# A change to a kernel

A Trainium2 kernel in Tile. Each change is traced through the code before it is run; then its result is given, and at the end why.

## The inputs

From the reference program:

~~~python
kernel_name = 'mk_recurrent_d1_jaxref_r8_9c4b99'
~~~

The reference program's inputs, by name, type and shape:

~~~text
L0_attn_u: float32 [2, 1024, 512]
L0_attn_Lambda_ri: float32 [64, 2]
L0_attn_p_ri: float32 [64, 2]
L0_attn_q_ri: float32 [64, 2]
L0_attn_Vc_ri: float32 [64, 64, 2]
L0_attn_Ct_ri: float32 [1, 64, 2]
L0_attn_Bp: float32 [64, 1]
L0_attn_D: float32 [1]
L0_attn_log_step: float32 [1]
L0_ffn_w1: float32 [1376, 512]
L0_ffn_w3: float32 [1376, 512]
L0_ffn_w2: float32 [512, 1376]
L0_ffn_lora_A1: float32 [16, 512]
L0_ffn_lora_B1: float32 [1376, 16]
L0_ffn_lora_A3: float32 [16, 512]
L0_ffn_lora_B3: float32 [1376, 16]
L0_ffn_lora_A2: float32 [16, 1376]
L0_ffn_lora_B2: float32 [512, 16]
~~~

## The kernel

This version passes the check below. Parts that the changes do not touch are left out, as marked.

~~~python
# ... lines 1 to 3 stand in the diff
import concourse.bass as bass
import concourse.tile as tile
from concourse import mybir
from concourse.masks import make_identity, make_upper_triangular
from concourse._compat import with_exitstack
F32 = mybir.dt.float32
I32 = mybir.dt.int32
AF = mybir.ActivationFunctionType
ALU = mybir.AluOpType
P = 128
DIM = 512
NDC = DIM // P
NST = 64
HID = 1376
NHC = (HID + P - 1) // P
R = 16
LORA_SCALE = 32.0 / 16.0
EPS = 1e-5
TB = 512
NTT = TB // P
NPAIR = NHC // 2
LAST = 2 * NPAIR
LASTR = HID - LAST * P
HALF = DIM // 2
JW = 2 * P
LSPLIT = 6 * P
A_AT = {1: 0, 2: 1, 3: 6, 4: 2, 5: 3, 6: 4, 7: 5}
B_AT = {1: 0, 2: 1, 3: 2, 4: 6, 5: 3, 6: 4, 7: 5}
PLACES = ((1, 0), (6, 3), (7, 5), (5, 6), (2, 8), (3, 9), (4, 11))
def newton_rsqrt(nc, pool, v, shape):
# ... lines 34 to 38 left out
    for _ in range(3):
        nc.vector.tensor_tensor(t, y, y, ALU.mult)
        nc.vector.scalar_tensor_tensor(t, t, -0.5, v, ALU.mult, ALU.mult)
        nc.vector.scalar_tensor_tensor(y, t, 1.5, y, ALU.add, ALU.mult)
    return y
def exp_neg(nc, pool, x, times):
    magic = 1.5 * 2.0**23
    n = pool.tile([P, 1], F32, tag="ex_n", name="ex_n")
    nx = pool.tile([P, 1], F32, tag="ex_x", name="ex_x")
    r = pool.tile([P, 1], F32, tag="ex_r", name="ex_r")
# ... lines 49 to 69 stand in the diff
    ctx: ExitStack,
    tc: tile.TileContext,
    x: bass.AP,
    s4_par: bass.AP,
    vcT: bass.AP,
    bp: bass.AP,
    w1T: bass.AP,
    w3T: bass.AP,
# ... lines 78 to 82 left out
    a2: bass.AP,
    b2T: bass.AP,
    half_row: bass.AP,
    half_col: bass.AP,
    dft: bass.AP,
    out: bass.AP,
):
    nc = tc.nc
# ... lines 91 to 97 stand in the diff
        tc.tile_pool(name="dram", bufs=1, space=bass.MemoryType.DRAM)
    )
    small = ctx.enter_context(tc.tile_pool(name="small", bufs=2))
    psum = ctx.enter_context(
        tc.tile_pool(name="psum", bufs=1, space=bass.MemoryType.PSUM)
    )
    banks = {"x": 2, "y": 2, "w": 2, "aux": 2}
    def bank(tag):
        return psum.tile([P, 512], F32, tag=tag, name=tag, bufs=banks[tag])
    def aux():
        return bank("aux")
# ... lines 109 to 111 left out
    ident = const.tile([P, P], F32, name="ident")
    tri = const.tile([P, P], F32, name="tri")
    conv = const.tile([P, DIM], F32, name="conv")
    xpool = ctx.enter_context(tc.tile_pool(name="xpool", bufs=1))
    wpool = ctx.enter_context(tc.tile_pool(name="wpool", bufs=2))
    xr = xpool.tile([P, 3, NSB, 2, TB], F32, name="xr")
# ... lines 118 to 120 left out
    upool = up.enter_context(tc.tile_pool(name="upool", bufs=1))
    xt = upool.tile([P, 4, NSB, 2, TB], F32, name="xt")
    t_in = {
        i: tinpool.tile([P, 7, TB], F32, name=f"t_in{i}") for i in (6, 7, 4)
    }
    b12 = [
        upool.tile([P, 2, TB], F32, tag=tag, name=f"b12_{sb}")
        for sb, tag in enumerate(("u3_one", "u3_three"))
# ... lines 129 to 213 stand in the diff
            return t_in[j][:, n, :]
        s, k = {1: (0, 0), 2: (0, 1), 5: (1, 0), 3: (1, 1)}[j]
        return (xr[:, n] if n < 3 else xt[:, n - 3])[:, s, k, :]
    lora = {}
    def load_lora(srcs, queue):
        lora["d"] = const.tile([P, DIM], F32, tag="lo_d", name="lo_d")
        lora["h"] = const.tile([P, LSPLIT], F32, tag="lo_h", name="lo_h")
        for half, (lo, hi) in enumerate(((0, LSPLIT), (LSPLIT, HID))):
            for i, (d, h) in enumerate(srcs):
                rows = slice(32 * (len(srcs) * half + i), 32 * (len(srcs) * half + i) + R)
                queue.dma_start(out=lora["d"][rows, :], in_=d)
                queue.dma_start(out=lora["h"][rows, : hi - lo], in_=h[:, lo:hi])
    def lora_factors(group, n, lo, width):
        half = int(lo >= LSPLIT)
        rows = slice(32 * (n * half + group), 32 * (n * half + group) + R)
        lo -= half * LSPLIT
        return lora["d"][rows, :], lora["h"][rows, lo : lo + width]
    def lora_product(ps, v, dc, lo, n, start=True):
# ... lines 232 to 240 left out
    def merge(to, ps):
        nc.vector.scalar_tensor_tensor(to, ps, LORA_SCALE, to, mult, add)
    def load_pair(c):
        w = wpool.tile([P, 8, 2, 2, P], F32, tag="w", name="w")
        for v, src in enumerate((w1T, w3T)):
            for half in range(2):
                slot = (1, 2, 0, 3)[2 * v + half]
                rows = src[half * HALF : (half + 1) * HALF, 2 * c * P : 2 * (c + 1) * P]
                nc.sync.dma_start(
                    out=w[:, slot].rearrange("p k m h -> p k (m h)"),
                    in_=rows.rearrange("(k p) h -> p k h", p=P),
                )
        return w
    def merge_pair(c, w, half, tag="aux"):
        ps = [bank(tag), bank(tag)]
        for k in range(2):
            for v in range(2):
# ... lines 258 to 273 stand in the diff
        s[j] = upool.tile([P, 7, P], F32, tag=f"s{j}", name=f"s{j}")
        first, second, op = {
            1: (a21, a22, add),
            2: (s.get(5), a11, sub),
            3: (a11, a21, sub),
            4: (a12, s.get(6), sub),
        }[name]
        nc.vector.tensor_tensor(s[j], first, second, op)
    def weight_operand(w, s, i, j):
        n = A_AT[i]
        if j in (1, 2, 4):
            k, m = {1: (0, 0), 2: (1, 0), 4: (1, 1)}[j]
# ... lines 286 to 297 stand in the diff
            for v in range(2):
                lora_product(
# ... lines 300 to 309 stand in the diff
        nc.vector.tensor_tensor(s[:, 2], a11, a21, sub)
        nc.vector.tensor_tensor(s[:, 3], a12, s[:, 1], sub)
        return [a11, a12, a22, *(s[:, i] for i in range(4))]
    w2 = {}
    def load_w2():
        load_lora(((b2T, a2),), nc.sync)
        w2["a"] = wpool.tile([P, 8, DIM], F32, tag="w", name="w2_a")
        w2["b"] = const.tile([P, 3, DIM], F32, tag="w2b", name="w2_b")
# ... lines 318 to 324 left out
    def w2_chunk(fc):
        return w2["a"][:, fc] if fc < 8 else w2["b"][: P if fc < LAST else LASTR, fc - 8]
    def merge_down(fc):
        rows = P if fc < LAST else LASTR
        ps = aux()
        d, h = lora_factors(0, 1, fc * P, rows)
        nc.tensor.matmul(
            ps[:rows, :],
            lhsT=h,
            rhs=d,
# ... lines 335 to 376 stand in the diff
                pb[:, c : c + 1],
                lhsT=s4["vc"][:, c, :, :].rearrange("m h n -> m (h n)"),
                rhs=s4["bp"],
# ... lines 380 to 406 stand in the diff
                ps[:, lc * 8 : (lc + 1) * 8],
                lhsT=s4["res"][:, lc * P : (lc + 1) * P],
                rhs=s4["wv"].rearrange("p v c -> p (v c)"),
# ... lines 410 to 441 stand in the diff
            a_r, a_i = ar[:, lc : lc + 1], ai[:, lc : lc + 1]
# ... lines 443 to 450 stand in the diff
        plus, minus = aux(), aux()
        for t1 in range(NDC):
            terms = {0: [], 1: []}
            for lc in range(NDC):
                e_r, e_i = edft[:, 0, lc, :], edft[:, 1, lc, :]
                z_r, z_i = zr[:, lc, :], zi[:, lc, :]
                for sign, z, e in (
# ... lines 458 to 461 left out
                )[lc * t1 % 4]:
                    terms[sign].append((z, e))
            for sign, ps in enumerate((plus, minus)):
                for n, (z, e) in enumerate(terms[sign]):
                    nc.tensor.matmul(
                        ps[:, t1 * P : (t1 + 1) * P],
                        lhsT=z,
                        rhs=e,
# ... lines 470 to 481 stand in the diff
                ps,
                lhsT=lhsT,
                rhs=rhs,
                start=first and i == 0,
                stop=i == len(pairs) - 1,
                skip_group_check=True,
            )
    class Chain:
        def __init__(self, pairs, rows, keep, got):
            self.pairs, self.rows, self.keep, self.got = pairs, rows, keep, got
        def snapshot(self, o):
            t = self.keep(o)[: self.rows, :]
# ... lines 494 to 500 stand in the diff
            if i == 1:
                self.x = bank("x")[:rows, :]
            elif i == 7:
                self.y = bank("y")[:rows, :]
            to = self.w if i == 2 else self.y if i in (7, 4) else self.x
            product(to, self.pairs(i), i in (1, 7))
            if i == 1:
# ... lines 508 to 522 stand in the diff
                "j p t -> p j t"
            ),
            in_=g.rearrange("p (j t) -> p j t", j=NJ),
        )
    class Gate:
# ... lines 528 to 540 stand in the diff
        def pairs(i):
            n = B_AT[i]
            b = xr[:, n, sb] if n < 3 else xt[:, n - 3, sb]
# ... lines 544 to 551 stand in the diff
    def pair_chains(c, w, s, order):
        st = {}
        def at(name, o):
            key, n = (name + "_one", o - 11) if o < 20 else (name + "_three", o - 21)
            if key not in st:
                st[key] = upool.tile(
                    [P, 2, TB], F32, tag=key, name=key, bufs=2 if key == "ua_three" else 1
                )
            return st[key][:, n, :]
        def plus(o, to, a, b):
            (nc.vector if o < 20 else nc.gpsimd).tensor_tensor(to, a, b, add)
        def chain(j):
            gate = (
# ... lines 565 to 602 left out
    def conv_product(lhs, sb, tok):
        y = aux()
        for sc in range(NDC):
            nc.tensor.matmul(
                y[:, sc * P :],
                lhsT=lhs[sc // 2][:, sb, sc % 2, tok],
                rhs=conv[:, : DIM - sc * P],
                start=(sc == 0),
# ... lines 611 to 688 stand in the diff
                )
        else:
# ... lines 691 to 704 stand in the diff
            g_in[grp] = pool.tile([P, NHC, 2, JW], F32, tag="g2", name="g2", bufs=1)
        for lo in chunks:
            rows, hi = (P, lo + 2) if lo < LAST else (LASTR, NHC)
            nc.sync.dma_start(
                out=g_in[grp][:rows, lo:hi], in_=g_dram[grp, :rows, lo:hi]
            )
    def second_stage():
        tin.close()
        pool = second["pool"] = ctx.enter_context(
            tc.tile_pool(name="second", bufs=1, side="right", reuse_waits="tile")
        )
        b12 = second["b12"] = pool.tile([P, NSB, 2, TB], F32, name="b12_again")
# ... lines 717 to 720 left out
        wld = pool.tile([P, HALF], F32, name="wld")[:LASTR, :]
        pieces = ((w2["a"], 0, 4), (w2["b"], 4, 1))
        b11, b21, b12_, b22 = (
# ... lines 724 to 730 left out
        tw = [tw3[:, 0], tw3[:, 1], tw3[:, 2], tw1]
        cut = [[t[:, lo : lo + m] for _, lo, m in pieces] for t in tw]
        for to, one, other in (
            (0, b12_, b11),
            (1, b22, cut[0]),
# ... lines 736 to 743 stand in the diff
            [w2_chunk(k + 2 * c)[:, n * HALF : (n + 1) * HALF] for c in range(NPAIR)]
            for n in range(2)
            for k in range(2)
# ... lines 747 to 828 stand in the diff
    lp, lc, j = np.arange(P)[:, None], np.arange(NDC)[None, :], np.arange(P)
    l = 4 * lp + lc
    cos, sin = np.cos(np.pi * l / DIM), np.sin(np.pi * l / DIM)
    turn = 2.0 * np.pi * (l[:, :, None] * j % DIM) / DIM
    return {
        "half_row": np.concatenate([cos.T.ravel(), sin.T.ravel()])[None, :].astype(np.float32),
        "half_col": np.stack([cos, sin, cos / DIM, sin / DIM], axis=1).astype(np.float32),
        "dft": np.stack([np.cos(turn), np.sin(turn)], axis=1).astype(np.float32),
# ... lines 837 to 848 left out
    s4_par = np.concatenate(
        [
            np.concatenate([states, states], axis=0),
            np.broadcast_to(attn("log_step").reshape(1, 1), (P, 1)),
            np.broadcast_to(attn("D").reshape(1, 1), (P, 1)),
        ],
# ... lines 855 to 890 left out
~~~

## The check

Each version is built for the chip and then run in the instruction-level simulator with its race detector on. The run must end, and the outputs must be finite and agree with the reference within bounds. A version can fail by a data race, a semaphore race, a deadlock, NaN or inf, wrong values, a read of memory that it has not written, or a refusal by the build. The simulator fills memory that was never written with NaN and refuses most reads of bytes that still belong to an earlier tile. Tile gives a tile its slot at its first write; tiles of one tag take their slots in the order in which the code first writes them, while other ready work may be reordered; a deadlock over slots is found when the kernel is built.

## Change 1, to the kernel above

~~~diff
--- before.py
+++ after.py
@@ -1,3 +1,5 @@
+import heapq
+import itertools
 import math
 from collections import deque
 from contextlib import ExitStack
@@ -49,21 +51,31 @@
     p = pool.tile([P, 1], F32, tag="ex_p", name="ex_p")
     two_n = pool.tile([P, 1], I32, tag="ex_2n", name="ex_2n")
     nc.vector.tensor_scalar(nx, x, -1.0, None, ALU.mult)
+    yield
     nc.vector.tensor_scalar(n, nx, math.log2(math.e), magic, ALU.mult, ALU.add)
+    yield
     nc.vector.tensor_scalar(n, n, magic, None, ALU.subtract)
+    yield
     nc.vector.tensor_scalar(n, n, -126.0, 127.0, ALU.max, ALU.min)
+    yield
     nc.vector.scalar_tensor_tensor(r, n, -0.693359375, nx, ALU.mult, ALU.add)
+    yield
     nc.vector.scalar_tensor_tensor(r, n, 2.12194440e-4, r, ALU.mult, ALU.add)
+    yield
     nc.vector.tensor_scalar(
         p, r, 1.0 / math.factorial(8), 1.0 / math.factorial(7), ALU.mult, ALU.add
     )
+    yield
     for k in range(6, -1, -1):
         nc.vector.tensor_scalar(p, p, r, 1.0 / math.factorial(k), ALU.mult, ALU.add)
+        yield
     nc.vector.tensor_scalar(two_n, n, 127.0, 2.0**23, ALU.add, ALU.mult)
+    yield
     out = pool.tile([P, 1], F32, tag="ex_out", name="ex_out")
     nc.vector.scalar_tensor_tensor(
         out, p, times, two_n.bitcast(F32), ALU.mult, ALU.mult
     )
+    yield
     return out
 @with_exitstack
 def s4_gated_ffn(
@@ -91,7 +103,10 @@
     NB = x.shape[0] // TB
     NSB = NB // 2
     NJ = TB // JW
-    ctx.enter_context(tc.manual_schedule(engines={mybir.EngineType.PE}))
+    et = mybir.EngineType
+    ctx.enter_context(
+        tc.manual_schedule(engines={et.PE, et.DVE, et.Activation, et.Pool})
+    )
     add, sub, mult = ALU.add, ALU.subtract, ALU.mult
     const = ctx.enter_context(tc.tile_pool(name="const", bufs=1))
     dram = ctx.enter_context(
@@ -129,85 +144,89 @@
     ]
     def value(tag="s"):
         return upool.tile([P, TB], F32, tag=tag, name=tag, bufs={"s": 8, "c": 4}[tag])
-    last = {}
-    def late(*kinds):
-        stack = ExitStack()
-        for kind in kinds:
-            stack.enter_context(tc.issue_after(last[kind]))
-        return stack
+    events, now = [], [0.0]
+    def at(place, what):
+        heapq.heappush(events, (place, next(count), what))
+    def after(delay, what):
+        at(now[0] + delay, what)
+    count = itertools.count()
     def load_x(b):
+        room = (None, None, t_in[4], t_in[6])[b]
         tiles = []
         for tt in range(NTT):
-            t = value()
+            t = value() if room is None else room[:, tt, :]
             nc.sync.dma_start(out=t, in_=x[bass.ds(b * TB + tt * P, P), :])
             tiles.append(t)
         return tiles
-    def norm_parts(b, xt_in):
-        mv = small.tile([P, NTT, 2], F32, tag="mv", name="mv")
-        for tt in range(NTT):
+    norms = {}
+    def norm_stats(b, tiles):
+        if b not in norms:
+            norms[b] = small.tile([P, NTT, 2], F32, tag="mv", name="mv")
+        for tt in tiles:
             stats = small.tile([P, 6], F32, tag="stats", name="stats")
-            nc.vector.bn_stats(stats, xt_in[tt])
-            nc.vector.bn_aggr(mv[:, tt, :], stats)
+            nc.vector.bn_stats(stats, x_in[b][tt])
+            nc.vector.bn_aggr(norms[b][:, tt, :], stats)
+    def norm_root(b):
+        mv = norms[b]
         veps = small.tile([P, NTT], F32, tag="veps", name="veps")
         nc.vector.tensor_scalar(veps, mv[:, :, 1], EPS, None, add)
         rstd = newton_rsqrt(nc, small, veps, [P, NTT])
         shift = small.tile([P, NTT], F32, tag="shift", name="shift")
         nc.vector.scalar_tensor_tensor(shift, mv[:, :, 0], -1.0, rstd, mult, mult)
-        xn = []
-        for tt in range(NTT):
-            t = xt_in[tt]
+        norms[b] = (rstd, shift)
+    def normalize(b):
+        rstd, shift = norms[b]
+        for tt, t in enumerate(x_in[b]):
+            one = slice(tt, tt + 1)
             if tt % 2 == 0:
                 nc.scalar.activation(
-                    t, t, AF.Identity, bias=shift[:, tt : tt + 1], scale=rstd[:, tt : tt + 1]
+                    t, t, AF.Identity, bias=shift[:, one], scale=rstd[:, one]
                 )
             else:
-                nc.gpsimd.tensor_scalar(
-                    t, t, rstd[:, tt : tt + 1], shift[:, tt : tt + 1], mult, add
-                )
-            xn.append(t)
+                nc.gpsimd.tensor_scalar(t, t, rstd[:, one], shift[:, one], mult, add)
+    def transpose(b, tiles):
         sb, low = divmod(b, 2)
-        def part(tt):
+        for tt in tiles:
             ps = aux()
             for dc in range(NDC):
                 nc.tensor.transpose(
-                    ps[:, dc * P : (dc + 1) * P], xn[tt][:, dc * P : (dc + 1) * P], ident
+                    ps[:, dc * P : (dc + 1) * P],
+                    x_in[b][tt][:, dc * P : (dc + 1) * P],
+                    ident,
                 )
-            at = slice(tt * P, (tt + 1) * P)
+            at_ = slice(tt * P, (tt + 1) * P)
+            halves = ps.rearrange("p (c k t) -> p c k t", c=2, k=2)
             if low == 0:
-                nc.scalar.copy(
-                    xr[:, 0:2, sb, :, at], ps.rearrange("p (c k t) -> p c k t", c=2, k=2)
-                )
+                nc.scalar.copy(xr[:, 0:2, sb, :, at_], halves)
             else:
-                halves = ps.rearrange("p (c k t) -> p c k t", c=2, k=2)
-                nc.scalar.copy(b12[sb][:, :, at], halves[:, 0])
-                nc.scalar.copy(xr[:, 2, sb, :, at], halves[:, 1])
-        return [lambda tt=tt: part(tt) for tt in range(NTT)]
-    def outer_token_sums(sb):
+                nc.scalar.copy(b12[sb][:, :, at_], halves[:, 0])
+                nc.scalar.copy(xr[:, 2, sb, :, at_], halves[:, 1])
+    def outer_token_sum(sb, name):
         b11, b21, b22 = (xr[:, i, sb] for i in range(3))
         t = [xt[:, i, sb] for i in range(4)]
-        nc.vector.tensor_tensor(t[0], b12[sb], b11, sub)
-        nc.vector.tensor_tensor(t[1], b22, t[0], sub)
-        nc.vector.tensor_tensor(t[2], b22, b12[sb], sub)
-        nc.vector.tensor_tensor(t[3], b21, t[1], sub)
+        one, other = {
+            1: (b12[sb], b11),
+            2: (b22, t[0]),
+            3: (b22, b12[sb]),
+            4: (b21, t[1]),
+        }[name]
+        nc.vector.tensor_tensor(t[name - 1], one, other, sub)
     def spill():
         for sb in range(NSB):
             nc.sync.dma_start(out=b12_dram[:, sb], in_=b12[sb])
         nc.sync.dma_start(out=i12_dram, in_=xr[:, :, 1, 0, :])
-    def inner_token_sums(names):
-        for name in names:
-            for src, lo, n in ((xr, 0, 3), (xt, 3, 4)):
-                to = {i: t[:, lo : lo + n, :] for i, t in t_in.items()}
-                b11, b21, b12_, b22 = (
-                    src[:, :, s, k, :] for s in range(2) for k in range(2)
-                )
-                if name == 3:
-                    nc.vector.tensor_tensor(to[7], b22, b12_, sub)
-                elif name == 2:
-                    nc.vector.tensor_tensor(to[6], to[7], b11, add)
-                elif name == 4:
-                    nc.vector.tensor_tensor(to[4], b21, to[6], sub)
-                else:
-                    nc.vector.tensor_tensor(b12_, b12_, b11, sub)
+    def inner_token_sum(name, raw):
+        src, lo, n = (xr, 0, 3) if raw else (xt, 3, 4)
+        to = {i: t[:, lo : lo + n, :] for i, t in t_in.items()}
+        b11, b21, b12_, b22 = (src[:, :, s, k, :] for s in range(2) for k in range(2))
+        if name == 3:
+            nc.vector.tensor_tensor(to[7], b22, b12_, sub)
+        elif name == 2:
+            nc.vector.tensor_tensor(to[6], to[7], b11, add)
+        elif name == 4:
+            nc.vector.tensor_tensor(to[4], b21, to[6], sub)
+        else:
+            nc.vector.tensor_tensor(b12_, b12_, b11, sub)
     def token_operand(i, j):
         n = B_AT[i]
         if j in t_in:
@@ -258,16 +277,16 @@
                 n = slice(k * 2 * P, (k + 1) * 2 * P)
                 lora_product(ps[v][:, n], v, 2 * half + k, 2 * c * P, 2 * P, k == 0)
         for v in range(2):
-            slot = (1, 2, 0, 3)[2 * v + half]
-            merge(w[:, slot].rearrange("p k m h -> p (k m h)"), ps[v])
-    def outer_weight_sums(w):
+            to = w[:, (1, 2, 0, 3)[2 * v + half]].rearrange("p k m h -> p (k m h)")
+            after(1.6 + v, lambda to=to, v=v: merge(to, ps[v]))
+    def outer_weight_sums(w, names=(1, 2, 3, 4)):
         a21, a11, a12, a22, s1, s2, s3, s4_ = (
             w[:, i].rearrange("p k m h -> p (k m h)") for i in range(8)
         )
-        nc.vector.tensor_tensor(s1, a21, a22, add)
-        nc.vector.tensor_tensor(s2, s1, a11, sub)
-        nc.vector.tensor_tensor(s3, a11, a21, sub)
-        nc.vector.tensor_tensor(s4_, a12, s2, sub)
+        sums = {1: (s1, a21, a22, add), 2: (s2, s1, a11, sub), 3: (s3, a11, a21, sub)}
+        sums[4] = (s4_, a12, s2, sub)
+        for name in names:
+            nc.vector.tensor_tensor(*sums[name])
     def inner_weight_sum(w, s, name):
         a11, a12, a21, a22 = (w[:, 1:, k, m, :] for m in range(2) for k in range(2))
         j = {1: 5, 2: 6, 3: 7, 4: 3}[name]
@@ -286,12 +305,16 @@
             return w[:, 1 + n, k, m, :]
         return s[j][:, n, :]
     def load_last():
-        w = upool.tile([P, 2, NDC, LASTR], F32, tag="s3", name="w_last")
+        both = const.tile([P, 2, 2 * NDC * LASTR], F32, tag="w2b", name="last")
+        w, s = (
+            both[:, i].rearrange("p (a b h) -> p a b h", a=n, h=LASTR)
+            for i, n in enumerate((2, 4))
+        )
         for v, src in enumerate((w1T, w3T)):
             nc.sync.dma_start(
                 out=w[:, v], in_=src[:, LAST * P :].rearrange("(dc p) h -> p dc h", p=P)
             )
-        return w
+        return w, s
     def lora_last():
         ps = [bank("y"), bank("y")]
         for dc in range(NDC):
@@ -300,10 +323,9 @@
                     ps[v][:, dc * LASTR : (dc + 1) * LASTR], v, dc, LAST * P, LASTR
                 )
         return ps
-    def merge_last(w, ps):
+    def merge_last(w, s, ps):
         for v in range(2):
             merge(w[:, v].rearrange("p c h -> p (c h)"), ps[v][:, : NDC * LASTR])
-        s = upool.tile([P, 4, 2, LASTR], F32, tag="s7", name="s_last")
         a11, a12, a21, a22 = (w[:, v, 2 * k : 2 * k + 2] for v in range(2) for k in range(2))
         nc.vector.tensor_tensor(s[:, 0], a21, a22, add)
         nc.vector.tensor_tensor(s[:, 1], s[:, 0], a11, sub)
@@ -335,42 +357,55 @@
             start=True,
             stop=True,
         )
-        merge(w2_chunk(fc), ps[:rows, :])
+        after(1.6, lambda: merge(w2_chunk(fc), ps[:rows, :]))
     s4 = {}
     def s4_tile(shape, name, **kw):
         return upool.tile(shape, F32, name=name, **kw)
     def s4_loads():
         par = s4["par"] = s4_tile([P, 10], "par")
-        nc.gpsimd.dma_start(out=par, in_=s4_par)
+        nc.sync.dma_start(out=par, in_=s4_par)
         vc = s4["vc"] = s4_tile([NST, 2, 2, NST], "vc")
         for half in range(2):
-            nc.gpsimd.dma_start(out=vc[:, :, half, :], in_=vcT)
+            nc.sync.dma_start(out=vc[:, :, half, :], in_=vcT)
         bp_sb = s4["bp"] = s4_tile([NST, 1], "bp_sb")
-        nc.gpsimd.dma_start(out=bp_sb, in_=bp)
+        nc.sync.dma_start(out=bp_sb, in_=bp)
         hcol = s4["hcol"] = s4_tile([P, 4, NDC], "hcol")
-        nc.gpsimd.dma_start(out=hcol, in_=half_col)
+        nc.sync.dma_start(out=hcol, in_=half_col)
         s4["trig"] = const.tile([P, 3, DIM], F32, tag="w2b", name="trig")
-        nc.gpsimd.dma_start(
+        nc.sync.dma_start(
             out=s4["trig"][:, :2].rearrange("p a l -> p (a l)"),
             in_=half_row.to_broadcast([P, 2 * DIM]),
         )
+    def pause(n):
+        for _ in range(n):
+            yield
     def s4_resolvent():
         par, trig = s4["par"], s4["trig"]
         cos, sin, im = (trig[:, i, :] for i in range(3))
         lam_r, lam_i = par[:, 0:1], par[:, 1:2]
-        two_over_step = exp_neg(nc, upool, par[:, 8:9], 2.0)
+        two_over_step = yield from exp_neg(nc, upool, par[:, 8:9], 2.0)
         den = s4_tile([P, DIM], "den", tag="s4u")
         re, sq = cos, sin
         nc.vector.tensor_scalar(sq, sin, two_over_step, None, mult)
+        yield
         nc.vector.scalar_tensor_tensor(im, cos, lam_i, sq, mult, sub)
+        yield
         nc.vector.tensor_scalar(re, cos, lam_r, -1.0, mult, mult)
+        yield
         nc.vector.tensor_tensor(den, re, re, mult)
+        yield
         nc.vector.tensor_tensor(sq, im, im, mult)
+        yield
         nc.vector.tensor_tensor(den, den, sq, add)
-        nc.vector.reciprocal(den, den)
+        yield
+        for n in range(NDC):
+            nc.vector.reciprocal(den[:, n * P : (n + 1) * P], den[:, n * P : (n + 1) * P])
+            yield
         res = den
         nc.vector.tensor_tensor(res[:NST, :], re[:NST, :], den[:NST, :], mult)
+        yield
         nc.vector.tensor_tensor(res[NST:, :], im[NST:, :], den[NST:, :], mult)
+        yield
         pb = aux()
         for c in range(2):
             nc.tensor.matmul(
@@ -380,27 +415,38 @@
                 start=True,
                 stop=True,
             )
+        yield from pause(3)
         y = s4_tile([P, 2, 2], "y")
         nc.vector.tensor_copy(y[:, :, 0], pb[:, 0:2])
+        yield
         nc.vector.tensor_copy(y[:, :, 1], par[:, 6:8])
+        yield
         v = s4_tile([P, 2, 2, 2], "v4")
         tmp = s4_tile([P, 2], "vtmp")
         for i in range(2):
             xr_, xi = par[:, 2 + 2 * i : 3 + 2 * i], par[:, 3 + 2 * i : 4 + 2 * i]
             nc.vector.tensor_scalar(tmp, y[:, 1, :], xi, None, mult)
+            yield
             nc.vector.scalar_tensor_tensor(v[:, i, :, 0], y[:, 0, :], xr_, tmp, mult, add)
+            yield
             nc.vector.tensor_scalar(tmp, y[:, 0, :], xi, None, mult)
+            yield
             nc.vector.scalar_tensor_tensor(v[:, i, :, 1], y[:, 1, :], xr_, tmp, mult, sub)
+            yield
         v4 = v.rearrange("p a b c -> p (a b) c")
         wv = s4_tile([P, 4, 2], "wv")
         nc.vector.tensor_copy(wv[:NST], v4[:NST])
+        yield
         nc.vector.tensor_scalar(wv[NST:, :, 0], v4[NST:, :, 1], -1.0, None, mult)
+        yield
         nc.vector.tensor_copy(wv[NST:, :, 1], v4[NST:, :, 0])
+        yield
         s4["res"], s4["wv"] = res, wv
+        yield from pause(8)
     def s4_roots():
         hcol = s4["hcol"]
         edft = s4["edft"] = const.tile([P, 3, NDC, P], F32, tag="w2b", name="edft")
-        nc.gpsimd.dma_start(out=edft[:, :2], in_=dft)
+        nc.sync.dma_start(out=edft[:, :2], in_=dft)
         ps = aux()
         for lc in range(NDC):
             nc.tensor.matmul(
@@ -410,32 +456,39 @@
                 start=True,
                 stop=True,
             )
+        yield from pause(3)
         k = s4_tile([P, NDC, 8], "k")
         nc.vector.tensor_copy(k.rearrange("p c v -> p (c v)"), ps[:, : NDC * 8])
+        yield
         k00r, k00i, k01r, k01i, k10r, k10i, k11r, k11i = (k[:, :, i] for i in range(8))
         cos, sin, cos_l, sin_l = (hcol[:, i, :] for i in range(4))
         def op(name, a, b, o):
             t = s4_tile([P, NDC], name)
             nc.vector.tensor_tensor(t, a, b, o)
+            yield
             return t
         mul = mult
-        dr = op("dr", k11r, cos, mul)
+        dr = yield from op("dr", k11r, cos, mul)
         nc.vector.tensor_scalar(dr, dr, 1.0, None, add)
-        di = op("di", k11i, cos, mul)
-        nr = op("nr", k10r, cos, mul)
-        ni = op("ni", k10i, cos, mul)
-        d2 = op("d2", op("t0", dr, dr, mul), op("t1", di, di, mul), add)
+        yield
+        di = yield from op("di", k11i, cos, mul)
+        nr = yield from op("nr", k10r, cos, mul)
+        ni = yield from op("ni", k10i, cos, mul)
+        d2 = yield from op("d2", (yield from op("t0", dr, dr, mul)), (yield from op("t1", di, di, mul)), add)
         nc.vector.reciprocal(d2, d2)
-        qr = op("qr", op("t2", nr, dr, mul), op("t3", ni, di, mul), add)
-        qi = op("qi", op("t4", ni, dr, mul), op("t5", nr, di, mul), sub)
+        yield
+        qr = yield from op("qr", (yield from op("t2", nr, dr, mul)), (yield from op("t3", ni, di, mul)), add)
+        qi = yield from op("qi", (yield from op("t4", ni, dr, mul)), (yield from op("t5", nr, di, mul)), sub)
         nc.vector.tensor_tensor(qr, qr, d2, mul)
+        yield
         nc.vector.tensor_tensor(qi, qi, d2, mul)
-        mr = op("mr", op("t6", k01r, qr, mul), op("t7", k01i, qi, mul), sub)
-        mi = op("mi", op("t8", k01r, qi, mul), op("t9", k01i, qr, mul), add)
-        er = op("er", k00r, mr, sub)
-        ei = op("ei", k00i, mi, sub)
-        ar = op("ar", op("u0", er, cos_l, mul), op("u1", ei, sin_l, mul), sub)
-        ai = op("ai", op("u2", er, sin_l, mul), op("u3_", ei, cos_l, mul), add)
+        yield
+        mr = yield from op("mr", (yield from op("t6", k01r, qr, mul)), (yield from op("t7", k01i, qi, mul)), sub)
+        mi = yield from op("mi", (yield from op("t8", k01r, qi, mul)), (yield from op("t9", k01i, qr, mul)), add)
+        er = yield from op("er", k00r, mr, sub)
+        ei = yield from op("ei", k00i, mi, sub)
+        ar = yield from op("ar", (yield from op("u0", er, cos_l, mul)), (yield from op("u1", ei, sin_l, mul)), sub)
+        ai = yield from op("ai", (yield from op("u2", er, sin_l, mul)), (yield from op("u3_", ei, cos_l, mul)), add)
         z = (edft[:, 2], s4_tile([P, NDC, P], "zi", tag="s4u"))
         for lc in range(NDC):
             e_r, e_i = edft[:, 0, lc, :], edft[:, 1, lc, :]
@@ -443,8 +496,11 @@
             for i, (f, g, o) in enumerate(((a_i, a_r, add), (a_r, a_i, sub))):
                 tz = s4_tile([P, P], "tz")
                 nc.vector.tensor_scalar(tz, e_i, f, None, mul)
+                yield
                 nc.vector.scalar_tensor_tensor(z[i][:, lc, :], e_r, g, tz, mul, o)
+                yield
         s4["z"] = z
+        yield from pause(8)
     def s4_matrix():
         edft = s4["edft"]
         zr, zi = s4["z"]
@@ -470,12 +526,18 @@
                         start=n == 0,
                         stop=n == len(terms[sign]) - 1,
                     )
+            yield
+        yield from pause(3)
         nc.vector.tensor_copy(conv, minus)
+        yield
         nc.vector.tensor_tensor(conv, plus, conv, sub)
+        yield
         nc.vector.tensor_tensor(conv[:, :P], conv[:, :P], tri, mult)
+        yield
         nc.vector.scalar_tensor_tensor(
             conv[:, :P], ident, s4["par"][:, 9:10], conv[:, :P], mult, add
         )
+        yield
     def product(ps, pairs, first):
         for i, (lhsT, rhs) in enumerate(pairs):
             nc.tensor.matmul(
@@ -494,7 +556,7 @@
             nc.scalar.copy(t, self.x)
             return t
         def total(self, o, t):
-            last["dve"] = nc.vector.tensor_tensor(t, t, self.y, add).ins
+            nc.vector.tensor_tensor(t, t, self.y, add)
             self.got(o, t)
         def step(self, i):
             rows = self.rows
@@ -508,15 +570,16 @@
                 self.w = bank("w")[:rows, :]
                 nc.scalar.copy(self.w, self.x)
             elif i == 2:
-                self.got(11, self.w)
+                after(1.2, lambda: self.got(11, self.w))
             elif i == 6:
                 self.s2 = self.snapshot(21)
             elif i == 5:
-                self.total(22, self.snapshot(22))
+                s4_ = self.snapshot(22)
+                after(2.1, lambda: self.total(22, s4_))
             elif i == 3:
-                self.got(12, self.x)
+                after(1.2, lambda: self.got(12, self.x))
             elif i == 4:
-                self.total(21, self.s2)
+                after(1.2, lambda: self.total(21, self.s2))
     def store_g(g, rows, chunk, sb, low):
         nc.sync.dma_start(
             out=g_dram[sb * NJ : (sb + 1) * NJ, :rows, chunk, low, :].rearrange(
@@ -528,13 +591,20 @@
         def __init__(self, rows, chunk, sb):
             self.rows, self.chunk, self.sb, self.c = rows, chunk, sb, {}
         def put(self, o, c, src=None):
+            if o < 20:
+                after(0.7, lambda: self.silu(o, c, src))
+            else:
+                self.c[o] = c
+                self.pair_up()
+        def silu(self, o, c, src):
+            nc.scalar.activation(c, c if src is None else src, AF.Silu)
             self.c[o] = c
-            if o in (11, 12):
-                nc.scalar.activation(c, c if src is None else src, AF.Silu)
+            self.pair_up()
+        def pair_up(self):
             for low, (one, three) in enumerate(((11, 21), (12, 22))):
-                if o in (one, three) and one in self.c and three in self.c:
-                    g = self.c[three]
-                    last["pool"] = nc.gpsimd.tensor_tensor(g, self.c[one], g, mult).ins
+                if one in self.c and three in self.c:
+                    g, act = self.c.pop(three), self.c.pop(one)
+                    nc.gpsimd.tensor_tensor(g, act, g, mult)
                     store_g(g, self.rows, self.chunk, self.sb, low)
     def last_chain(ab, sb):
         a, gate = ab, Gate(LASTR, LAST, sb)
@@ -544,8 +614,7 @@
             return [(a[A_AT[i]][:, k, :], b[:, k, :]) for k in range(2)]
         def got(o, c):
             if o < 20:
-                t = value("c")[:LASTR, :]
-                gate.put(o, t, c)
+                gate.put(o, value("c")[:LASTR, :], c)
             else:
                 gate.put(o, c)
         return Chain(pairs, LASTR, lambda o: value(), got)
@@ -611,78 +680,110 @@
                 stop=(sc == NDC - 1),
             )
         return y
-    events = []
-    def at(place, what):
-        events.append((place, len(events), what))
-    def add_chain(n, ch):
-        for i, p in PLACES:
-            at(7 * n + p, lambda i=i: ch.step(i))
-    x_in = [load_x(0)]
+    def add_chain(n, ch, places=PLACES):
+        made = []
+        def step(i):
+            if not made:
+                made.append(ch())
+            made[0].step(i)
+        for i, p in places:
+            at(7 * n + p, lambda i=i: step(i))
+    x_in = {0: load_x(0)}
     warm = const.tile([P, 1], F32, name="warm")
     nc.gpsimd.memset(warm, 0.0)
+    load_lora(((a1, b1T), (a3, b3T)), nc.scalar)
     nc.scalar.activation(warm, warm, AF.Silu)
-    load_lora(((a1, b1T), (a3, b3T)), nc.scalar)
-    w_last = load_last()
-    x_in.append(load_x(1))
+    x_in[1] = load_x(1)
     make_identity(nc, ident)
     make_upper_triangular(nc, tri, 1.0, diag=True)
-    ps_last = lora_last()
-    for part in norm_parts(0, x_in[0]):
-        part()
+    w_last, s_last = load_last()
     w_pair, s_pair = {0: load_pair(0)}, {c: {} for c in range(NPAIR)}
-    ab_last = merge_last(w_last, ps_last)
-    for part in norm_parts(1, x_in[1]):
-        part()
-    outer_token_sums(0)
+    x_in[2], x_in[3] = load_x(2), load_x(3)
+    w_pair[1] = load_pair(1)
+    for b in range(2):
+        norm_stats(b, range(NTT))
+        norm_root(b)
+        normalize(b)
+        if b == 0:
+            ps_last = lora_last()
+        transpose(b, range(NTT))
+    ab_last = merge_last(w_last, s_last, ps_last)
     merge_pair(0, w_pair[0], 0, "w")
     merge_pair(0, w_pair[0], 1)
-    for sb in range(NSB):
-        add_chain(sb, last_chain(ab_last, sb))
+    def pair_chain(c, n):
+        def make():
+            if c not in pairs_made:
+                pairs_made[c] = pair_chains(c, w_pair[c], s_pair[c], orders[c])
+            return pairs_made[c][n]
+        return make
+    pairs_made, orders = {}, {}
+    for c in range(NPAIR):
+        orders[c] = (1, 2, 6, 7, 5, 3, 4)
+    orders[0] = (1, 2, 3, 6, 7, 5, 4)
+    orders[NPAIR - 1] = (1, 2, 6, 7, 4, 5, 3)
+    early = dict(PLACES)
+    add_chain(0, lambda: last_chain(ab_last, 0), {**early, 2: 2}.items())
+    add_chain(1, pair_chain(0, 0), {**early, 1: -6, 2: -4.5}.items())
+    add_chain(2, pair_chain(0, 1))
+    add_chain(3, lambda: last_chain(ab_last, 1))
+    for n in range(2, 7):
+        add_chain(n + 2, pair_chain(0, n))
+    for name in (1, 2, 3, 4):
+        at(0.5, lambda name=name: outer_token_sum(0, name))
+        at(3.2, lambda name=name: outer_weight_sums(w_pair[0], (name,)))
+        at(18.6 + 0.3 * name, lambda name=name: outer_token_sum(1, name))
+    at(20.1, spill)
+    at(4.4, lambda: norm_stats(2, range(4)))
+    at(5.4, lambda: norm_stats(3, range(2)))
+    at(8.3, lambda: norm_stats(3, range(2, 4)))
     for b in (2, 3):
-        def block(b=b):
-            parts[b] = norm_parts(b, load_x(b))
-        parts = {}
-        at(4 * (b - 2) - 1, block)
-        for tt in range(NTT):
-            at(4 * (b - 2) + tt, lambda b=b, tt=tt: parts[b][tt]())
-    at(4, lambda: outer_weight_sums(w_pair[0]))
-    at(8, lambda: outer_token_sums(1))
-    at(8, spill)
-    at(9, lambda: w_pair.update({1: load_pair(1)}))
-    at(12, lambda: inner_token_sums((3, 2, 4)))
-    at(18.5, lambda: inner_token_sums((1,)))
-    for name, when in ((1, 12), (2, 12), (4, 20), (3, 20)):
+        at(8.5, lambda b=b: norm_root(b))
+        at(9.5 + b, lambda b=b: normalize(b))
+        for i in range(2):
+            at(10.5 + 2 * b + i, lambda b=b, i=i: transpose(b, range(2 * i, 2 * i + 2)))
+    for name, when in ((1, 12.7), (2, 13.7), (4, 14.7), (3, 33.3)):
         at(when, lambda name=name: inner_weight_sum(w_pair[0], s_pair[0], name))
-    first = 2 * 7
+    for name, raw, when in (
+        (3, True, 20.3),
+        (3, False, 21.4),
+        (2, True, 22.6),
+        (2, False, 24.6),
+        (4, True, 26.6),
+        (4, False, 29.6),
+        (1, True, 34.6),
+        (1, False, 36.6),
+    ):
+        at(when, lambda name=name, raw=raw: inner_token_sum(name, raw))
+    s4_work = itertools.chain.from_iterable(
+        f() for f in (s4_resolvent, s4_roots, s4_matrix)
+    )
     for c in range(NPAIR):
-        order = (
-            (1, 2, 3, 6, 7, 5, 4)
-            if c == 0
-            else (1, 2, 6, 7, 4, 5, 3)
-            if c == NPAIR - 1
-            else (1, 2, 6, 7, 5, 3, 4)
-        )
-        t0 = first + 49 * c
-        def begin(c=c, order=order, t0=t0):
-            chains = pair_chains(c, w_pair[c], s_pair[c], order)
-            pending.update({(c, n): ch for n, ch in enumerate(chains)})
-        pending = {}
-        at(t0 - 0.5, begin)
-        for n in range(7):
-            for i, p in PLACES:
-                at(t0 + 7 * n + p, lambda c=c, n=n, i=i: pending[c, n].step(i))
+        t0 = 14 + 49 * c
+        def ready(j):
+            n = orders[c].index(j)
+            return 7 * (n + (2 if c == 0 and n > 1 else 0)) + (0 if c == 0 else t0) + 18.3 - 7 * (
+                c > 0
+            )
         if c + 1 < NPAIR:
             nx = c + 1
             def step(what, *args, nx=nx):
                 return lambda: what(nx, w_pair[nx], *args)
             if c > 0:
                 at(t0 + 5, lambda nx=nx: w_pair.update({nx: load_pair(nx)}))
-            at(t0 + 14.5, step(merge_pair, 0))
-            at(t0 + 18.5, step(merge_pair, 1))
-            at(t0 + 22.5, lambda nx=nx: outer_weight_sums(w_pair[nx]))
-            last5 = t0 + 7 * order.index(5) + 11.5
-            last3 = t0 + 7 * order.index(3) + 11.5
-            for name, when in ((3, t0 + 40.5), (1, last5), (2, last5), (4, max(last3, last5))):
+            t1 = t0 + (24 if c == 0 else 12)
+            at(t1 + 0.5, step(merge_pair, 0))
+            at(t1 + 4.5, step(merge_pair, 1))
+            for name in (1, 2, 3, 4):
+                at(
+                    t1 + 7.4 + name,
+                    lambda nx=nx, name=name: outer_weight_sums(w_pair[nx], (name,)),
+                )
+            for name, when in (
+                (3, ready(7)),
+                (1, ready(5)),
+                (2, ready(5) + 1),
+                (4, max(ready(3), ready(5) + 2)),
+            ):
                 at(
                     when,
                     lambda nx=nx, name=name: inner_weight_sum(w_pair[nx], s_pair[nx], name),
@@ -691,14 +792,11 @@
             at(t0 + 5, load_w2)
             for fc in range(NHC):
                 at(t0 + 13.5 + 2 * fc, lambda fc=fc: merge_down(fc))
-        if 1 <= c <= 3:
-            def s4_part(what):
-                with late("dve", "pool"):
-                    what()
-            if c == 1:
-                at(t0 + 0.5, lambda: s4_part(s4_loads))
-            what = (s4_resolvent, s4_roots, s4_matrix)[c - 1]
-            at(t0 + 8.5, lambda what=what: s4_part(what))
+        if c == 0:
+            at(t0 + 40, s4_loads)
+        elif c < 4:
+            for n in range(49):
+                at(t0 + n + 0.6, lambda: next(s4_work, None))
     g_in, second = {}, {}
     def load_g(pool, grp, chunks):
         if grp not in g_in:
@@ -736,8 +834,10 @@
             (2, b22, b12_),
             (3, b21, cut[1]),
         ):
-            for a, b, c in zip(cut[to], one, other):
-                nc.vector.tensor_tensor(a, b, c, sub)
+            for n, abc in enumerate(zip(cut[to], one, other)):
+                after(
+                    1.5 + 2 * to + n, lambda abc=abc: nc.vector.tensor_tensor(*abc, sub)
+                )
         wl = [w2_chunk(LAST)[:, n * HALF : (n + 1) * HALF] for n in range(2)]
         nc.vector.tensor_tensor(wld, wl[0], wl[1], sub)
         second["w"] = [
@@ -747,82 +847,98 @@
         ]
         second["tw"] = [[t[:, c] for c in range(NPAIR)] for t in tw]
         second["wl"] = [*wl, wld]
-    at(first + 49 * (NPAIR - 1) + 41, second_stage)
-    for _, _, what in sorted(events, key=lambda e: e[:2]):
+    at(14 + 49 * (NPAIR - 1) + 41, second_stage)
+    while events:
+        now[0], _, what = heapq.heappop(events)
         what()
     nc.sync.dma_start(out=xr[:, :, 1, 0, :], in_=i12_dram)
     up.close()
     work = ctx.enter_context(tc.tile_pool(name="work2", bufs=2, reuse_waits="tile"))
     b11, b21, b12_, b22 = second["w"]
     tw, (wl0, wl1, wld) = second["tw"], second["wl"]
-    def finish(o, y, b, tt):
-        row = b * TB + tt * P
-        o, src = o
-        xin = work.tile([P, DIM], F32, tag="xin", name="xin", bufs=4)
-        nc.sync.dma_start(out=xin, in_=x[bass.ds(row, P), :])
-        if src is None:
-            nc.scalar.activation(o, o, AF.Silu)
-        else:
-            nc.scalar.activation(o[:, :HALF], o[:, :HALF], AF.Silu)
-            nc.scalar.activation(o[:, HALF:], src, AF.Silu)
-        nc.vector.tensor_tensor(o, o, y, mult)
-        nc.gpsimd.tensor_tensor(o, o, xin, add)
-        nc.sync.dma_start(out=out[bass.ds(row, P), :], in_=o)
-    lhs = [[xr[:, 0], xr[:, 1]], [second["b12"], xr[:, 2]]]
-    for grp in range(NSB * NJ):
-        sb, jj = divmod(grp, NJ)
-        if grp > 0:
-            pool = second["pool"] if grp % 2 == 0 else work
-            load_g(pool, grp, range(0, NHC, 2))
+    def group_sums(grp):
         g = g_in[grp]
         s = work.tile([P, 4, NPAIR, JW], F32, tag="s2", name="s2", bufs=2)
         a11, a12, a21, a22 = (
             g[:, k:LAST:2, m, :] for m in range(2) for k in range(2)
         )
-        nc.vector.tensor_tensor(s[:, 0], a21, a22, add)
-        nc.vector.tensor_tensor(s[:, 1], s[:, 0], a11, sub)
-        nc.vector.tensor_tensor(s[:, 2], a11, a21, sub)
-        nc.vector.tensor_tensor(s[:, 3], a12, s[:, 1], sub)
-        gl = g[:LASTR, LAST]
-        for j in range(JW // P):
-            tt = jj * (JW // P) + j
-            tok, cut = slice(tt * P, (tt + 1) * P), slice(j * P, (j + 1) * P)
-            xb = bank("x")[:, :HALF]
-            wy = bank("y")
-            wb, yb = wy[:, :HALF], wy[:, HALF:]
-            def mul(ps, a, b, start=False, more=()):
-                product(
-                    ps, [(a[:, c, cut], b[c]) for c in range(NPAIR)] + list(more), start
-                )
-            def snapshot(name):
-                t = work.tile([P, HALF], F32, tag=name, name=name, bufs=2)
-                nc.scalar.copy(t, xb)
-                return t
-            def total(to, t, ps):
-                nc.vector.tensor_tensor(to, t, ps, add)
-            o0, o1 = (work.tile([P, DIM], F32, tag="o", name="o", bufs=6) for _ in range(2))
-            y = [None, None]
-            if grp == 0 and j == 0:
-                y[0] = conv_product(lhs[0], sb, tok)
-            mul(xb, a11, b11, True)
-            s1 = snapshot("z1")
-            mul(wb, a12, b21, True, [(gl[:, 0, cut], wl0)])
-            total(o0[:, :HALF], s1, wb)
-            mul(xb, s[:, 1], tw[1])
-            s2 = snapshot("z2")
-            mul(yb, s[:, 2], tw[2], True, [(gl[:, 1, cut], wl1)])
-            mul(xb, s[:, 0], tw[0])
-            s4_ = snapshot("z4")
-            total(o1[:, HALF:], s4_, yb)
-            if y[0] is None:
-                y[0] = conv_product(lhs[0], sb, tok)
-            mul(xb, s[:, 3], b22, False, [(gl[:, 0, cut], wl1)])
-            if y[1] is None:
-                y[1] = conv_product(lhs[1], sb, tok)
-            finish((o0, xb), y[0], 2 * sb, tt)
-            mul(yb, a22, tw[3], False, [(gl[:, 1, cut], wld)])
-            total(o1[:, :HALF], s2, yb)
-            finish((o1, None), y[1], 2 * sb + 1, tt)
+        parts = [
+            lambda n=n, a=a, b=b, op=op: nc.vector.tensor_tensor(s[:, n], a, b, op)
+            for n, a, b, op in (
+                (0, a21, a22, add),
+                (1, s[:, 0], a11, sub),
+                (2, a11, a21, sub),
+                (3, a12, s[:, 1], sub),
+            )
+        ]
+        return (a11, a12, a22, s, g[:LASTR, LAST]), deque(parts)
+    def unit(grp, j, read, parts):
+        sb, jj = divmod(grp, NJ)
+        a11, a12, a22, s, gl = read
+        tt = jj * (JW // P) + j
+        tok, cut = slice(tt * P, (tt + 1) * P), slice(j * P, (j + 1) * P)
+        xb = bank("x")[:, :HALF]
+        wy = bank("y")
+        wb, yb = wy[:, :HALF], wy[:, HALF:]
+        o0, o1 = (work.tile([P, DIM], F32, tag="o", name="o", bufs=6) for _ in range(2))
+        xin = [work.tile([P, DIM], F32, tag="xin", name="xin", bufs=4) for _ in range(2)]
+        rows = [bass.ds((2 * sb + h) * TB + tt * P, P) for h in range(2)]
+        for h in range(2):
+            nc.sync.dma_start(out=xin[h], in_=x[rows[h], :])
+        def mul(ps, a, b, start=False, more=()):
+            product(
+                ps, [(a[:, c, cut], b[c]) for c in range(NPAIR)] + list(more), start
+            )
+            if parts:
+                parts.popleft()()
+        def snapshot(name):
+            t = work.tile([P, HALF], F32, tag=name, name=name, bufs=2)
+            nc.scalar.copy(t, xb)
+            return t
+        def silu(to, src):
+            nc.scalar.activation(to, src, AF.Silu)
+        def result(o, y, h):
+            nc.vector.tensor_tensor(o, o, y, mult)
+            nc.gpsimd.tensor_tensor(o, o, xin[h], add)
+            nc.sync.dma_start(out=out[rows[h], :], in_=o)
+        first = grp == 0 and j == 0
+        if first:
+            y0 = conv_product(lhs[0], sb, tok)
+        mul(xb, a11, b11, True)
+        s1 = snapshot("z1")
+        mul(wb, a12, b21, True, [(gl[:, 0, cut], wl0)])
+        nc.vector.tensor_tensor(o0[:, :HALF], s1, wb, add)
+        mul(xb, s[:, 1], tw[1])
+        s2 = snapshot("z2")
+        silu(o0[:, :HALF], o0[:, :HALF])
+        mul(yb, s[:, 2], tw[2], True, [(gl[:, 1, cut], wl1)])
+        mul(xb, s[:, 0], tw[0])
+        s4_ = snapshot("z4")
+        nc.vector.tensor_tensor(o1[:, HALF:], s4_, yb, add)
+        if not first:
+            y0 = conv_product(lhs[0], sb, tok)
+        mul(xb, s[:, 3], b22, False, [(gl[:, 0, cut], wl1)])
+        silu(o0[:, HALF:], xb)
+        y1 = conv_product(lhs[1], sb, tok)
+        result(o0, y0, 0)
+        mul(yb, a22, tw[3], False, [(gl[:, 1, cut], wld)])
+        nc.vector.tensor_tensor(o1[:, :HALF], s2, yb, add)
+        silu(o1, o1)
+        result(o1, y1, 1)
+    lhs = [[xr[:, 0], xr[:, 1]], [second["b12"], xr[:, 2]]]
+    read, parts = group_sums(0)
+    while parts:
+        parts.popleft()()
+    for grp in range(NSB * NJ):
+        ahead = grp + 1 < NSB * NJ
+        if ahead:
+            pool = second["pool"] if grp % 2 else work
+            load_g(pool, grp + 1, range(0, NHC, 2))
+        unit(grp, 0, read, deque())
+        if ahead:
+            following, parts = group_sums(grp + 1)
+        unit(grp, 1, read, parts)
+        read = following
 _OUT = ((2, 1024, 512), "float32")
 def _tables():
     import numpy as np
~~~

### Trace

1. The diff, hunk by hunk.
 - Imports: `heapq`, `itertools`.
 - `exp_neg`: becomes a generator with a yield after each DVE operation.
 - `manual_schedule`: widened from PE to PE, DVE, Activation and Pool.
 - Scheduling helpers: a heap of events, `at`, `after`, `now`.
 - `load_x`: blocks 2 and 3 land in `t_in[4]` and `t_in[6]`.
 - Norm, transpose and token sums: split into small functions.
 - `merge_pair`, `merge_down`: the PSUM merges are deferred by `after` (tags `aux`, `w`).
 - `load_last`: uses tag `w2b` in place of `s3` and `s7`.
 - `s4_*`: generators, with loads moved to the sync queue.
 - `Chain`, `Gate`: deferred `got`, `total`, silu.
 - Main list: new places, and chain 1 started early.
 - `s4_work`: one `next` per unit place, c = 1..3.
 - `second_stage`: differences deferred.
 - Tail: `unit`, `group_sums`, loads one group ahead.

2. `load_last`. NHC = 11, LAST = 10, LASTR = 1376 - 1280 = 96. The tile is [P, 2, 2·4·96] = 1536 elements, exactly 3·512 as the other `w2b` tiles. `a=2` gives b = 4 and `a=4` gives b = 2, which are the shapes that `merge_last` indexes. The next `w2b` tile, `trig`, is first written at place 14 + 40 = 54. The second last chain ends its PE work at 7·3 + 11 = 32. Closed.

3. `load_x` for b = 2, 3 fills `room[:, tt, :]` of [P, 7, 512]. The transposes that read it run at 10.5 + 2b + i, so up to 17.5. The first `inner_token_sum`, at 20.3, writes `t_in[7]`; `t_in[6]` is written at 22.6 and `t_in[4]` at 26.6. All come after the reads. `small` has two buffers, and `rstd`, `shift` for b = 2 and 3 need two. Closed.

4. Early chain. `merge_pair(0, w_pair[0], 0, "w")` runs before the loop with `now` = 0.0, so `after(1.6 + v, ...)` puts its merges at 1.6 (slot 1) and 2.6 (slot 0). `add_chain(1, pair_chain(0, 0), {**early, 1: -6, 2: -4.5}.items())` puts step 1 at 7 - 6 = 1. Which weight does it read? `n = A_AT[1]` = 0, j = 1, so `w[:, 1 + n, k, m, :]` is slot 1. The code therefore reads slot 1 at place 1 and merges into it at 1.6: the product sees the weight without its LoRA part. This is a values fault whose size depends on LoRA inputs that are not printed. Step 2 at 2.5 reads slot 2, merged at 1.6, which is in order.

5. Does the `w` tag block there? Chain 0 copies into a `w` bank on ACT at place 0, while both banks are held until the DVE merges at 1.6 and 2.6. Those merges need only PE work already issued (lora products, and for slot 1 the read at place 1 with its own `x` bank). DVE does not sit behind ACT's wait: its entries before are token sums on data already produced. No cycle.

6. `aux` has 2 banks, and the S4 pieces now hold them across yields while other events also take them. `s4_matrix` takes `plus, minus = aux(), aux()`, then writes a part per `t1` with a yield after each. Both banks are held until `nc.vector.tensor_copy(conv, minus)` and `nc.vector.tensor_tensor(conv, plus, conv, sub)`. Can a `merge_pair`, which also takes two `aux` banks, fall between? This needs the yields counted.

7. `s4_resolvent`. `exp_neg`: 7 yields up to the first `p`, 7 in the loop, `two_n`, `out`, making 16. Then sq, im, re, den, sq, den reach 22; four reciprocals 26; two `res` 28. The `pb` matmuls run in call 29, with `pause(3)` to 31. Two copies 33; eight for `v` 41; three for `wv` 44; `pause(8)` 52.

8. `s4_roots`. Matmuls in call 53, pause to 55, `k` 56, `dr` 57, plus one 58, `di`, `nr`, `ni` 61, `t0`, `t1`, `d2` 64, reciprocal 65, `qr` group 68, `qi` group 71, two scalings 73, `mr` 76, `mi` 79, `er`, `ei` 81, `ar` 84, `ai` 87. The `z` loop is 4·2·2 = 16, to 103. `pause(8)` ends at 111.

9. So `s4_matrix` does t1 = 0 in call 112, t1 = 1 in 113, t1 = 2 in 114, t1 = 3 in 115. Calls are 49 per c: c = 1 has 1–49, c = 2 has 50–98, c = 3 has 99–147. Call 112 is c = 3, n = 13, and call 115 is n = 16. With `at(t0 + n + 0.6, ...)` and t0 = 14 + 147 = 161, the four parts stand at 174.6, 175.6, 176.6 and 177.6. The DVE reads come after `pause(3)`: call 116 gives the first pause, so the copy is in call 119, at 181.6.

10. `merge_pair` for c = 3 (NPAIR = 5, so c + 1 = 4 passes the test): t1 = t0 + 12 = 173; halves at 173.5 and `t1 + 4.5` = 177.5. Half 0 takes both `aux` banks at 173.5 and its merges stand at 175.1 and 176.1. `plus` and `minus` wait for those merges, which depend only on the PE work at 173.5, so they get the banks. Half 1 at 177.5 then asks for two more `aux` banks, 0.1 before the t1 = 3 part at 177.6.

11. Does this close into a cycle? PE is in `manual_schedule`, so its order is the code's. Half 1's first `lora_product` write needs the bank of `plus` or that of `minus`. `plus` is released only after the DVE subtraction, which needs every matmul into `plus`, the t1 = 3 part included. That part stands behind half 1 on PE. `minus` is held likewise by t1 = 3 and the copy at 181.6. There are two banks and no third. PE waits on itself through DVE: a cycle independent of timing. Slots are given at first write in code order within the tag, so half 1 cannot be overtaken.

12. Could left-out lines change the count? Every yield is an added line in the diff, and the left-out lines 458 to 461 lie outside it. The count would have to be smaller by one to put t1 = 3 at 176.6. The recount of each group gives 52, 59 (53 to 111), then the parts, so it stands. Even with t1 = 3 earlier, release would still follow from DVE later without PE, so only this interleaving locks.

13. The rest, briefly. `pb` is taken at call 29 (c = 1, n = 28) and read at 32, away from the merges at t0 + 12.5 and 16.5. The `s4_roots` bank is taken in call 53 (c = 2, n = 3) and read at n = 6: clear. `merge_down` takes one bank every 2 places and merges after 1.6: clear. In the tail, `g2` has one buffer in each of two pools and the load ahead alternates between them. A loaded group's reuse waits on DVE and PE reads already issued. The Trainium skill's page on PSUM gives no mechanism that would free a bank here; slots are a matter of the builder.

14. Weighing. Two faults stand: the unmerged weight in step 4, a wrong value seen only at the end of a run, and the `aux` cycle of steps 9 to 11, certain in code order and met when the kernel is built. The second comes first, so the forecast is a deadlock over the `aux` banks at half 1 of the merge for pair 4.

Verdict before the run: it deadlocks (chance of passing: 3 in 100).

### Result

The version deadlocked.

~~~text
DeadlockException: Deadlock detected!
Tile lo_d_1020 (needed by I-1022, InstDMACopy from kernel.py::243) is waiting for a slot of tag 'lo_d' (without tag= or offset=, a tile's tag is its name) of pool 'const' (bufs=1); all of that tag's slots are held by lo_d_103.
Tile lo_h_1021 (needed by I-1023, InstDMACopy from kernel.py::244) is waiting for a slot of tag 'lo_h' (without tag= or offset=, a tile's tag is its name) of pool 'const' (bufs=1); all of that tag's slots are held by lo_h_104.
Tile w2_b_1027 (needed by I-1029, InstDMACopy from kernel.py::343) is waiting for a slot of tag 'w2b' of pool 'const' (bufs=1); all of that tag's slots are held by edft_824.
Tile g2_1261 (needed by I-1262, InstDMACopy from kernel.py::806) is waiting for a slot of tag 'g2' (without tag= or offset=, a tile's tag is its name) of pool 'second' (bufs=1); all of that tag's slots are held by g2_1070.
Tile aux_988 (needed by I-990, InstMatmult from kernel.py::252) is waiting for a slot of tag 'aux' (without tag= or offset=, a tile's tag is its name) of pool 'psum' (bufs=2); all of that tag's slots are held by aux_960, aux_961.
If the tiles on a line above must be live at the same time, raise bufs= for their tag or give some of them another tag.
  line 1003, in kernel: with tile.TileContext(nc) as tc:
~~~

## Trying a fix

Steps 9 to 11 found it: aux_988, needed by I-990, is half 1's bank; aux_960 and aux_961 are `plus` and `minus`. Seven more pauses separate them. Two hidden faults are mended too: step 4's early read, and `pair_chain`, which the change schedules for pair 0 only.

~~~diff
--- before.py
+++ after.py
@@ -501,5 +501,5 @@
                 yield
         s4["z"] = z
-        yield from pause(8)
+        yield from pause(15)
     def s4_matrix():
         edft = s4["edft"]
@@ -724,9 +724,9 @@
     early = dict(PLACES)
     add_chain(0, lambda: last_chain(ab_last, 0), {**early, 2: 2}.items())
-    add_chain(1, pair_chain(0, 0), {**early, 1: -6, 2: -4.5}.items())
+    add_chain(1, pair_chain(0, 0), {**early, 1: -5.3, 2: -4.5}.items())
     add_chain(2, pair_chain(0, 1))
     add_chain(3, lambda: last_chain(ab_last, 1))
-    for n in range(2, 7):
-        add_chain(n + 2, pair_chain(0, n))
+    for n in range(2, 7 * NPAIR):
+        add_chain(n + 2, pair_chain(*divmod(n, 7)))
     for name in (1, 2, 3, 4):
         at(0.5, lambda name=name: outer_token_sum(0, name))
~~~

Half 1's merges end at 180.1; the matrix parts now start at 181.6 and release both banks by 189.6, before `load_w2` at 215. The early read moves to 1.7, after its merge at 1.6. Pairs 1 to 4 start their chains at 14 + 49c, as `ready` assumes, so their chunks of `g_dram` get written. The risk is in the left-out chain lines, whose slots now meet deferred readers across pairs. Chance of passing: 66 in 100.

The patched version passed the check.

The run confirms that the three edits together end the deadlock and give right values; the patched version was not run on a chip, and neither value edit was tested alone. The patch cures the fault. It gives up seven places of S4 progress and 0.7 place of chain 1's early start. Yield counts and event places alone keep the banks apart: `pb` and the `s4_roots` bank, also held across pauses, have no guard.

## Why change 1 failed

The rule that decides, from the message: a tile waits until a slot of its tag is free. Before the change `s4_matrix` took, filled and drained both banks in one event, so no other request came between.

For the chains the rule is plain: a chunk of `g_dram` that no chain stores is read unwritten. Before, `begin` made chains for each pair.

On a chip. The build stops while the instructions are being ordered, so no program exists and nothing reaches a chip.

The trace in hindsight. Steps 9 to 11 decided it; the yield count of steps 7 to 9 recounts correctly.

Step 12 is false: "only this interleaving locks". With t1 = 3 at 176.6 the copy would stand at 180.6, still behind half 1's merges at 179.1 and 180.1 on ordered DVE, and those need the held banks.

Step 14 is false: "Two faults stand". There is at least a third: the change deletes the `pending` chains and adds `pair_chain` only for c = 0, so pairs 1 to 4 are never multiplied.

Step 4's unmerged slot 1 follows from the code and was not run alone. The failing result settles the `aux` doubt only, since the build stopped before any value was computed.

To carry over. When a piece that holds slots of a tag is split into yielded events, place each event against other requests for that tag, on every engine whose order is now fixed by hand. When a loop of events is rewritten, check that every index still gets its events.
